# Attention prologue on the tensor engine, the sync engine's interleaved context and key-row loads, and the list of load semaphores

A Trainium2 kernel in raw Bass, reviewed for correctness before it was run.

## The reference

~~~python
import numpy as np
import jax
import jax.numpy as jnp
def _softmax(x, axis=-1):
    return jax.nn.softmax(x, axis=axis)
def _gelu(x):
    return jax.nn.gelu(x, approximate=True)
def _silu(x):
    return jax.nn.silu(x)
def _sigmoid(x):
    return jax.nn.sigmoid(x)
def _layernorm(x, axis=-1, eps=1e-05):
    m = jnp.mean(x, axis=axis, keepdims=True)
    v = jnp.var(x, axis=axis, keepdims=True)
    return (x - m) / jnp.sqrt(v + eps)
def _scatter_add(tgt, idx, src, axis=0):
    return tgt.at[idx].add(src)
def _segment_sum(src, seg, n):
    return jax.ops.segment_sum(src, seg, n)
kernel_name = 'mk_perceiver_d1_seqx_r8_a4fb94'
def setup_inputs(seed: int=0):
    np.random.seed(seed)
    _w = jnp.asarray
    def _rec_inputs():
        import jax
        import jax.numpy as jnp
        _rk = jax.random.key(seed)
        x = -0.0002928 + 1 * jax.random.normal(jax.random.fold_in(_rk, 1), (4, 128, 128), jnp.float32)
        _lenS = 128 - jax.random.randint(jax.random.fold_in(_rk, 7), (4,), 0, max(1, 128 // 4) + 1, jnp.int32)
        _lenS2 = 2048 - jax.random.randint(jax.random.fold_in(_rk, 8), (4,), 0, max(1, 2048 // 4) + 1, jnp.int32)
        _ctx_1024P = jax.random.normal(jax.random.fold_in(_rk, 11), (4, 16, 128), jnp.float32)
        _ctx_1024c = jax.random.dirichlet(jax.random.fold_in(_rk, 511), 0.3 * jnp.ones((16,), jnp.float32), (4, 2048))
        _ctx_1024t = jnp.einsum('bsk,bkd->bsd', _ctx_1024c, _ctx_1024P)
        _ctx_1024t = _ctx_1024t * jax.lax.rsqrt(jnp.mean(jnp.square(_ctx_1024t)) + 1e-12) * 0.953939
        ctx_1024 = -1.39393e-06 + 0.999914 * (_ctx_1024t + 0.3 * jax.random.normal(jax.random.fold_in(_rk, 611), (4, 2048, 128), jnp.float32))
        _validS = jnp.arange(128)[None, :] < _lenS[:, None]
        _validS2 = jnp.arange(2048)[None, :] < _lenS2[:, None]
        _causal = jnp.tril(jnp.ones((128, 128), dtype=bool))
        mask_1x1xSxS2_ff0 = jnp.where(jnp.ones((1, 1, 128, 2048), dtype=bool), 0.0, -1000000000.0).astype(jnp.float32)
        return (x, ctx_1024, mask_1x1xSxS2_ff0)
    x, ctx_1024, mask_1x1xSxS2_ff0 = _rec_inputs()
    def _L0_xattn_setup():
        import jax, jax.numpy as jnp
        import numpy as np
        D_MODEL = 128
        N_HEADS = 16
        HEAD_DIM = D_MODEL // N_HEADS
        key = jax.random.key(seed)
        ks = jax.random.split(key, 12)
        B, S = (2, 256)
        s = 1.0 / np.sqrt(D_MODEL)
        return {'Q': jax.random.normal(ks[0], (B, S, D_MODEL), jnp.float32), 'K': jax.random.normal(ks[1], (B, S, D_MODEL), jnp.float32), 'V': jax.random.normal(ks[2], (B, S, D_MODEL), jnp.float32), 'mask': jnp.zeros((1, 1, S, S), jnp.float32), 'Wq': jax.random.normal(ks[3], (D_MODEL, D_MODEL), jnp.float32) * s, 'bq': jnp.zeros((D_MODEL,), jnp.float32), 'Wk': jax.random.normal(ks[4], (D_MODEL, D_MODEL), jnp.float32) * s, 'bk': jnp.zeros((D_MODEL,), jnp.float32), 'Wv': jax.random.normal(ks[5], (D_MODEL, D_MODEL), jnp.float32) * s, 'bv': jnp.zeros((D_MODEL,), jnp.float32), 'Wo': jax.random.normal(ks[6], (D_MODEL, D_MODEL), jnp.float32) * s, 'bo': jnp.zeros((D_MODEL,), jnp.float32)}
    _L0_xattn_all = _L0_xattn_setup()
    _L0_xattn_in = {k: v for k, v in _L0_xattn_all.items() if k in ('Wq', 'bq', 'Wk', 'bk', 'Wv', 'bv', 'Wo', 'bo')}
    del _L0_xattn_all
    def _L0_attn_setup():
        import jax, jax.numpy as jnp
        import numpy as np
        import math
        EPS_A = 0.0001
        EPS = 1e-12
        def _l2_bounded(W, bound=1.0):
            sigma = jnp.linalg.svd(W, compute_uv=False)[0]
            return W / jnp.maximum(sigma / bound, 1.0)
        B, T, D = (4, 512, 128)
        N, D_out = (128, 128)
        key = jax.random.key(seed)
        ks = jax.random.split(key, 4)
        u = jax.random.normal(ks[0], (B, T, D), jnp.float32)
        W_in = 0.02 * jax.random.normal(ks[1], (N, D), jnp.float32)
        W_out = 0.02 * jax.random.normal(ks[2], (D_out, N), jnp.float32)
        Wp = 0.02 * jax.random.normal(ks[3], (3 * N, D), jnp.float32)
        bp = jnp.zeros((3 * N,), jnp.float32)
        rho, delta0 = (0.99, 1.0)
        alpha0 = -math.log(rho) / delta0
        alpha_log = jnp.full((N,), math.log(math.expm1(alpha0)), jnp.float32)
        delta_bias = jnp.full((N,), math.log(math.expm1(delta0)), jnp.float32)
        log_gamma = jnp.array(0.0, jnp.float32)
        return dict(u=u, W_in=W_in, W_out=W_out, Wp=Wp, bp=bp, alpha_log=alpha_log, delta_bias=delta_bias, log_gamma=log_gamma)
    _L0_attn_all = _L0_attn_setup()
    _L0_attn_in = {k: v for k, v in _L0_attn_all.items() if k in ('W_in', 'W_out', 'Wp', 'bp', 'alpha_log', 'delta_bias', 'log_gamma')}
    del _L0_attn_all
    def _L0_ffn_setup():
        import jax, jax.numpy as jnp
        import numpy as np
        def _binarize(w):
            alpha = jax.lax.stop_gradient(jnp.mean(jnp.abs(w), axis=1, keepdims=True))
            bw = alpha * jnp.sign(w)
            return w + jax.lax.stop_gradient(bw - w)
        key = jax.random.key(seed)
        k1, k2, k3, k4, k5 = jax.random.split(key, 5)
        D, H = (128, 512)
        x = jax.random.normal(k1, (64, 196, D), dtype=jnp.float32)
        w1 = jax.random.normal(k2, (H, D), dtype=jnp.float32) * 0.02
        b1 = jax.random.normal(k3, (H,), dtype=jnp.float32) * 0.02
        w2 = jax.random.normal(k4, (D, H), dtype=jnp.float32) * 0.02
        b2 = jax.random.normal(k5, (D,), dtype=jnp.float32) * 0.02
        return {'x': x, 'w1': w1, 'b1': b1, 'w2': w2, 'b2': b2}
    _L0_ffn_all = _L0_ffn_setup()
    _L0_ffn_in = {k: v for k, v in _L0_ffn_all.items() if k in ('w1', 'b1', 'w2', 'b2')}
    del _L0_ffn_all
    return {'x': x, 'ctx_1024': ctx_1024, 'mask_1x1xSxS2_ff0': mask_1x1xSxS2_ff0, 'L0_xattn_Wq': _L0_xattn_in['Wq'], 'L0_xattn_bq': _L0_xattn_in['bq'], 'L0_xattn_Wk': _L0_xattn_in['Wk'], 'L0_xattn_bk': _L0_xattn_in['bk'], 'L0_xattn_Wv': _L0_xattn_in['Wv'], 'L0_xattn_bv': _L0_xattn_in['bv'], 'L0_xattn_Wo': _L0_xattn_in['Wo'], 'L0_xattn_bo': _L0_xattn_in['bo'], 'L0_attn_W_in': _L0_attn_in['W_in'], 'L0_attn_W_out': _L0_attn_in['W_out'], 'L0_attn_Wp': _L0_attn_in['Wp'], 'L0_attn_bp': _L0_attn_in['bp'], 'L0_attn_alpha_log': _L0_attn_in['alpha_log'], 'L0_attn_delta_bias': _L0_attn_in['delta_bias'], 'L0_attn_log_gamma': _L0_attn_in['log_gamma'], 'L0_ffn_w1': _L0_ffn_in['w1'], 'L0_ffn_b1': _L0_ffn_in['b1'], 'L0_ffn_w2': _L0_ffn_in['w2'], 'L0_ffn_b2': _L0_ffn_in['b2']}
def reference(x, ctx_1024, mask_1x1xSxS2_ff0, L0_xattn_Wq, L0_xattn_bq, L0_xattn_Wk, L0_xattn_bk, L0_xattn_Wv, L0_xattn_bv, L0_xattn_Wo, L0_xattn_bo, L0_attn_W_in, L0_attn_W_out, L0_attn_Wp, L0_attn_bp, L0_attn_alpha_log, L0_attn_delta_bias, L0_attn_log_gamma, L0_ffn_w1, L0_ffn_b1, L0_ffn_w2, L0_ffn_b2):
    import jax
    import jax.numpy as jnp
    def _L0_xattn_ref(Q, K, V, mask, Wq, bq, Wk, bk, Wv, bv, Wo, bo):
        import jax, jax.numpy as jnp
        import numpy as np
        D_MODEL = 128
        N_HEADS = 16
        HEAD_DIM = D_MODEL // N_HEADS
        B, Sq, _ = Q.shape
        Sk = K.shape[1]
        q = (Q @ Wq.T + bq).reshape(B, Sq, N_HEADS, HEAD_DIM).transpose(0, 2, 1, 3)
        k = (K @ Wk.T + bk).reshape(B, Sk, N_HEADS, HEAD_DIM).transpose(0, 2, 1, 3)
        v = (V @ Wv.T + bv).reshape(B, Sk, N_HEADS, HEAD_DIM).transpose(0, 2, 1, 3)
        scores = jnp.einsum('bhqd,bhkd->bhqk', q, k) / jnp.sqrt(jnp.asarray(HEAD_DIM, q.dtype))
        scores = scores + mask
        attn = jax.nn.softmax(scores, axis=-1)
        out = jnp.einsum('bhqk,bhkd->bhqd', attn, v)
        out = out.transpose(0, 2, 1, 3).reshape(B, Sq, D_MODEL)
        return out @ Wo.T + bo
    def _L0_attn_ref(u, W_in, W_out, Wp, bp, alpha_log, delta_bias, log_gamma):
        import jax, jax.numpy as jnp
        import numpy as np
        import math
        EPS_A = 0.0001
        EPS = 1e-12
        def _l2_bounded(W, bound=1.0):
            sigma = jnp.linalg.svd(W, compute_uv=False)[0]
            return W / jnp.maximum(sigma / bound, 1.0)
        Win_n = _l2_bounded(W_in)
        Wout_n = _l2_bounded(W_out)
        u_scaled = jnp.exp(log_gamma) * jnp.einsum('btd,nd->btn', u, Win_n)
        raw = jnp.einsum('btd,kd->btk', u, Wp) + bp
        delta_raw, b_raw, c_raw = jnp.split(raw, 3, axis=-1)
        delta = jax.nn.softplus(delta_raw + delta_bias)
        alpha = jax.nn.softplus(alpha_log)
        a = jnp.minimum(jnp.exp(-delta * alpha), 1.0 - EPS_A)
        b = jnp.tanh(b_raw)
        c = jnp.tanh(c_raw)
        p = a * a + c * c
        r = b * b
        q = a * b
        disc = (p - r) * (p - r) + 4.0 * q * q
        lam_max = 0.5 * (p + r + jnp.sqrt(disc + EPS))
        sigma = jnp.sqrt(lam_max + EPS)
        scale = jnp.maximum(sigma, 1.0)
        a = a / scale
        b = b / scale
        c = c / scale
        bu = b * u_scaled
        def combine(left, right):
            a1, b1 = left
            a2, b2 = right
            return (a2 * a1, a2 * b1 + b2)
        a_p, b_p = jax.lax.associative_scan(combine, (a, bu), axis=1)
        z_bt = jnp.concatenate([jnp.zeros_like(b_p[:, :1]), b_p[:, :-1]], axis=1)
        y_hat = c * z_bt
        y = jnp.einsum('btn,on->bto', y_hat, Wout_n)
        return y
    def _L0_ffn_ref(x, w1, b1, w2, b2):
        import jax, jax.numpy as jnp
        import numpy as np
        def _binarize(w):
            alpha = jax.lax.stop_gradient(jnp.mean(jnp.abs(w), axis=1, keepdims=True))
            bw = alpha * jnp.sign(w)
            return w + jax.lax.stop_gradient(bw - w)
        bw1 = _binarize(w1)
        h = jnp.einsum('bsd,hd->bsh', x, bw1) + b1
        h = jax.nn.gelu(h, approximate=False)
        bw2 = _binarize(w2)
        out = jnp.einsum('bsh,dh->bsd', h, bw2) + b2
        return out
    x = x + _L0_xattn_ref(_layernorm(x, axis=-1), ctx_1024, ctx_1024, mask_1x1xSxS2_ff0, L0_xattn_Wq, L0_xattn_bq, L0_xattn_Wk, L0_xattn_bk, L0_xattn_Wv, L0_xattn_bv, L0_xattn_Wo, L0_xattn_bo)
    x = x + _L0_attn_ref(_layernorm(x, axis=-1), L0_attn_W_in, L0_attn_W_out, L0_attn_Wp, L0_attn_bp, L0_attn_alpha_log, L0_attn_delta_bias, L0_attn_log_gamma)
    x = x + _L0_ffn_ref(_layernorm(x, axis=-1), L0_ffn_w1, L0_ffn_b1, L0_ffn_w2, L0_ffn_b2)
    return x
_drawn_inputs = setup_inputs
def setup_inputs(seed=0):
    import zlib
    import numpy as np
    out = dict(_drawn_inputs(seed))
    spreads = {'L0_xattn_bq': (0.0, 0.376),
     'L0_xattn_bk': (0.0, 0.8),
     'L0_xattn_bv': (0.0, 0.1),
     'L0_xattn_bo': (0.0, 0.1),
     'L0_attn_bp': (0.0, 0.8),
     'L0_attn_alpha_log': (-4.595119953155518, 0.6),
     'L0_attn_delta_bias': (0.5413248538970947, 0.6)}
    factors = {'L0_attn_W_in': 5.559,
     'L0_attn_W_out': 5.318,
     'L0_attn_Wp': 5.494,
     'L0_ffn_b1': 8.0,
     'L0_ffn_b2': 3.169}
    for name, (base, spread) in spreads.items():
        noise = np.random.default_rng([zlib.crc32(name.encode()), seed]).standard_normal(out[name].shape)
        drawn = base * np.exp(spread * noise) if base else spread * noise
        out[name] = jnp.asarray(drawn.astype(out[name].dtype))
    for name, factor in factors.items():
        out[name] = (out[name] * factor).astype(out[name].dtype)
    return out
~~~

## The kernel before

This version passed the check below.

Parts that the change does not touch are left out, as marked.

~~~python
import concourse.bass as bass
from concourse import mybir
from contextlib import ExitStack
import math
F32 = mybir.dt.float32
BF16 = mybir.dt.bfloat16
I32 = mybir.dt.int32
ALU = mybir.AluOpType
ACT = mybir.ActivationFunctionType
AX = mybir.AxisListType
P = 128
HEAD_COLS = 9
SQUARINGS = 24
SQ_PERIOD = 3
TINY = 1e-30
LN_EPS = 1e-5
EPS = 1e-12
EPS_A = 1e-4
def perceiver_block(nc, x, ctx_in, mask, Wq, bq, Wk, bk, Wv, bv, Wo, bo, W_in, W_out, Wp, bp,
                    alpha_log, delta_bias, log_gamma, w1, b1, w2, b2, ident_in, gather_in, head_rows_in, out):
    B, T, D = x.shape
    KEYS = ctx_in.shape[1]
    HEADS = 16
    HD = D // HEADS
    PAIRS = HEADS // 2
    CHUNKS = KEYS // 512
    KT = KEYS // P
    HID = w1.shape[0]
    HB = HID // P
    TOK = B * T
    UNITS = PAIRS * CHUNKS
    LEAD = 8
    assert (T, D, CHUNKS, B, HD) == (128, 128, 4, 4, 8)
    K_BLOCKS = (0, 1, 2, 0, 1, 0)
    Q_BLOCKS = (0, 0, 0, 1, 1, 2)
    MAX_ROW = 16 * len(Q_BLOCKS)
    BK, BQ, BV, ALPHA, DBIAS, BP0, B1_0, VECS = 0, 1, 2, 3, 4, 5, 8, 12
    ctx = ExitStack()
    with ctx:
        def sb(name, shape, dt=F32):
            return ctx.enter_context(nc.sbuf_tensor(name, shape, dt))
        sems = {}
        def sem(name):
            sems[name] = ctx.enter_context(nc.semaphore(name))
            return sems[name]
        ident = sb("ident", [P, P])
        ident_bf = sb("ident_bf", [P, P], BF16)
        head_rows = sb("head_rows", [P, 2])
        gather = sb("gather", [P, 2 * HEAD_COLS])
        ones = sb("ones", [P, P])
        x_sb = sb("x_sb", [P, B, D])
# ... lines 52 to 57 left out
        W_IN, W_OUT, W_P, W_Q, W_O = 0, 1, 2, 5, 6
        w1T = sb("w1T", [P, HB, P])
        w2T = sb("w2T", [P, HB, D])
        vec_nat = sb("vec_nat", [VECS, P])
        vec = sb("vec", [P, VECS])
        log_gain = sb("log_gain", [P, 1])
        bo_rows = sb("bo_rows", [P, D])
        b2_rows = sb("b2_rows", [P, D])
# ... lines 66 to 68 left out
        var_eps = sb("var_eps", [P, B])
        rstd = sb("rstd", [P, B])
        neg_half = sb("neg_half", [P, B])
        xn = sb("xn", [P, B, D])
        xnT = sb("xnT", [P, TOK])
        q32 = sb("q32", [P, TOK])
        q_r1 = sb("q_r1", [P, TOK])
        q_parts = sb("q_parts", [P, 3, TOK], BF16)
        q_rows = sb("q_rows", [P, PAIRS, B, 2, T], BF16)
        ctx_buf = sb("ctx_buf", [P, CHUNKS, 4, D])
        ctxT = sb("ctxT", [P, 2, 512])
        k_parts = sb("k_parts", [P, 3, B * KEYS], BF16)
        k_r1 = sb("k_r1", [P, 2, 512])
        v_all = sb("v_all", [P, B * KT, HEADS * HEAD_COLS])
        k_rows = sb("k_rows", [P, 4, KEYS], BF16)
        q_max = sb("q_max", [P, 2, 2, T], BF16)
        v_now = sb("v_now", [P, 2, KT, 2 * HEAD_COLS])
        pmax = sb("pmax", [P, 2, 2, CHUNKS])
        negmax = sb("negmax", [P, 2, 2])
        nm_r1 = sb("nm_r1", [P, 2, 2])
        max_cols = sb("max_cols", [P, 2, 2, P], BF16)
        probs = sb("probs", [P, 4, 2, 512])
        oT_sb = sb("oT_sb", [P, 2, P])
        rden = sb("rden", [P, 2, 2])
        o_nat = w1_nat
        mask_sb = sb("mask_sb", [P, KEYS])
        mask_abs = sb("mask_abs", [P, 3])
        mask_flag_f = sb("mask_flag_f", [1, 1])
        mask_flag = sb("mask_flag", [1, 1], I32)
        gram = sb("gram", [P, 2, P])
        power = sb("power", [P, 2, 2, P])
        sq_junk = sb("sq_junk", [P, 2, P])
        fro = sb("fro", [P, 2])
        fro_inv = sb("fro_inv", [P, 2])
        ray = sb("ray", [P, 4])
        norm_inv = sb("norm_inv", [P, 2])
        ray_all = sb("ray_all", [P, 4])
        sv = sb("sv", [P, 12])
        w_abs = sb("w_abs", [P, HB + 1])
        ps = ctx.enter_context(nc.psum_tensor("ps", [P, 8, 512], F32))
        q_both = probs[:, 0:2, :, :].rearrange("p a b n -> p (a b n)").bitcast(BF16).rearrange(
            "p (i n) -> p i n", n=TOK)
        w_sgn = probs[:, 2, :, :].rearrange("p b (i n) -> p (b i) n", n=P)
        w_bin = probs[:, 3, :, :].rearrange("p b (i n) -> p (b i) n", n=P)
        gates = k_parts[:, :, :].rearrange("p a n -> p (a n)")[:, 0:18 * 2 * TOK].bitcast(F32).rearrange(
            "p (i n) -> p i n", n=TOK)
        (SP_ABS, SP_EXP, SP_LN, G_B, G_C, G_R, G_CC, G_A0, DELTA, U_S, G_A, G_Q, G_P, G_D, G_CS, G_S, G_L, G_INV
         ) = (gates[:, i, :] for i in range(18))
        STATE = q32[:, :]
        q_dram = nc.dram_tensor("q_parts_dram", (P, 3, TOK), BF16, kind="Internal").ap()
        ld = {n: sem("ld_" + n) for n in ("ident", "x", "kv", "vec_qk", "vec", "ssm", "w", "head_rows", "mlp", "mask", "rows", "gather", "log_gain", "wp")}
        ctx_loaded = [sem(f"ctx_loaded{c}") for c in range(CHUNKS)]
        ctx_turned = sem("ctx_turned")
        ctxT_ready = sem("ctxT_ready")
        k_done = sem("k_done")
        v_done = sem("v_done")
        k1_ready = sem("k1_ready")
        r1_ready = sem("r1_ready")
        k2_ready = sem("k2_ready")
        k3_ready = sem("k3_ready")
        v_ready = sem("v_ready")
        sq_done = sem("sq_done")
        pow_ready = sem("pow_ready")
        fro_ready = sem("fro_ready")
        fro_summed = sem("fro_summed")
        fro_inv_ready = sem("fro_inv_ready")
        k_rows_loaded = [sem(f"k_rows_loaded{s}") for s in range(4)]
        v_now_ready = sem("v_now_ready")
        scores_ready = sem("scores_ready")
        pmax_ready = sem("pmax_ready")
        negmax_ready = sem("negmax_ready")
        split_step = sem("split_step")
        max_turned = sem("max_turned")
        q_max_ready = sem("q_max_ready")
        keyscores_ready = sem("keyscores_ready")
        probs_ready = sem("probs_ready")
        pv_done = sem("pv_done")
        oT_ready = sem("oT_ready")
        o_turned = sem("o_turned")
        rden_ready = sem("rden_ready")
        o_ready = sem("o_ready")
        stored = sem("stored")
        def once(name):
            return sems[name] if name in sems else sem(name)
        def wait(eng, s, value):
            if isinstance(value, int) and value <= 0:
                return
            eng.wait_ge(s, value)
        def hold(eng, s, value):
            wait(eng, s, value)
            if not isinstance(value, int):
                eng.sem_inc(once("passed_a_hold"))
        def chunk_before(b, c, lag):
            if c >= lag:
                return b, c - lag
            return None if isinstance(b, int) and b == 0 else (b - 1, c - lag + CHUNKS)
        def loop_batches(eng, body):
            body(0)
            with eng.Fori(1, B - 1) as b:
                body(b)
            body(B - 1)
        HALF = TOK // 2
        halves = (range(0, B // 2), range(B // 2, B))
        TURN, PROJ = 2, 1
        RAW_DELTA, RAW_BC, RAW_U = 3, 0, 1
        Y, HIDDEN, OUT = 3, 0, 3
        def bank(h, i):
            return ps[:, 4 * h + i, :]
        def cols(h):
            return slice(HALF * h, HALF * h + HALF)
        block = ctx.enter_context(nc.Block())
        @block.sync
        def _(sp):
            def load_ctx(b, c):
                if not isinstance(b, int) or b > 0:
                    wait(sp, ctx_turned, 4 * (b - 1) + c + 1)
                sp.dma_start(ctx_buf[:, c, :, :],
                             ctx_in[bass.ds(b, 1), 512 * c:512 * c + 512, :].rearrange(
                                 "b (p j) d -> p (b j) d", j=4)).then_inc(ctx_loaded[c], 16)
            sp.dma_start(w_kv[:, 0, :], Wk).then_inc(ld["kv"], 16)
            load_ctx(0, 0)
            sp.dma_start(w_kv[:, 1, :], Wv).then_inc(ld["kv"], 16)
            sp.dma_start(w_nat[:, W_IN, :], W_in).then_inc(ld["ssm"], 16)
            sp.dma_start(w_nat[:, W_OUT, :], W_out).then_inc(ld["ssm"], 16)
            load_ctx(0, 1)
            sp.dma_start(x_sb[:, :, :], x.rearrange("b t d -> t b d")).then_inc(ld["x"], 16)
            load_ctx(0, 2)
            load_ctx(0, 3)
            for v, at in ((bv, BV), (alpha_log, ALPHA), (delta_bias, DBIAS), (bp, BP0), (b1, B1_0)):
                n = v.shape[0] // P
                sp.dma_start(vec_nat[at:at + n, :], v.rearrange("(a p) -> a p", p=P)).then_inc(ld["vec"], 16)
            sp.dma_start(w_nat[:, W_P:W_P + 3, :], Wp.rearrange("(a p) d -> p a d", p=P)).then_inc(ld["wp"], 16)
            sp.dma_start(w_nat[:, W_Q, :], Wq).then_inc(ld["w"], 16)
            sp.dma_start(w_nat[:, W_O, :], Wo).then_inc(ld["w"], 16)
            load_ctx(1, 0)
            sp.dma_start(w1_nat[:, :, :], w1.rearrange("(a p) d -> p a d", p=P)).then_inc(ld["mlp"], 16)
            sp.dma_start(w2_nat[:, :], w2).then_inc(ld["mlp"], 16)
            def load_pair(b, p, blocks=range(len(K_BLOCKS))):
                slot = p % 4
                wait(sp, keyscores_ready, 2 * CHUNKS * (PAIRS * b + p - 3))
                for block in blocks:
                    part = K_BLOCKS[block]
                    sp.dma_start(k_rows[16 * block:16 * block + 16, slot, :],
                                 k_parts[16 * p:16 * p + 16, part, bass.ds(b * KEYS, KEYS)]
                                 ).then_inc(k_rows_loaded[slot], 16)
            for c in range(1, CHUNKS):
                load_ctx(1, c)
            sp.dma_start(mask_sb[:, :], mask.rearrange("a b q k -> (a b q) k")).then_inc(ld["mask"], 16)
            load_ctx(2, 0)
            sp.wait_ge(once("q_parts_ready"), 1)
            sp.dma_start(q_dram, q_parts[:, :, :]).then_inc(once("q_stored"), 16)
            load_ctx(2, 1)
            sp.wait_ge(once("q_stored"), 16)
            for block, part in enumerate(Q_BLOCKS):
                sp.dma_start(q_both[16 * block:16 * block + 16, :, :],
                             q_dram[:, part, :].rearrange("(p r) n -> r p n", r=16)).then_inc(once("q_loaded"), 16)
            half = len(K_BLOCKS) // 2
            sp.wait_ge(once("k_pads_ready"), 1)
            sp.dma_start(k_rows[MAX_ROW:P, 2:4, :], k_rows[MAX_ROW:P, 0:2, :]).then_inc(once("k_pads_copied"), 16)
            for n in range(2 * CHUNKS, B * CHUNKS):
                if n > 2 * CHUNKS + 1:
                    load_ctx(n // CHUNKS, n % CHUNKS)
                i = n - 2 * CHUNKS
                if i == 0:
                    sp.wait_ge(k3_ready, CHUNKS)
                load_pair(0, i // 2, range(half * (i % 2), half * (i % 2) + half))
            def pairs(b, first=0):
                sp.wait_ge(k3_ready, CHUNKS * b + CHUNKS)
                for p in range(first, PAIRS):
                    load_pair(b, p)
            pairs(0, 4)
            with sp.Fori(1, B) as b:
                pairs(b)
            for h in range(2):
                sp.wait_ge(once("out_ready"), h + 1)
                sp.dma_start(out[2 * h:2 * h + 2, :, :].rearrange("b t d -> t b d"), xn[:, 2 * h:2 * h + 2, :]
                             ).then_inc(stored, 16)
            sp.wait_ge(stored, 32)
        @block.tensor
        def _(pe):
            pe.wait_ge(ld["ident"], 16)
            def turn(dst, src):
                return pe.transpose(dst, src, ident[:, :])
            pe.wait_ge(ld["kv"], 32)
            for i in range(2):
                turn(ps[:, 1, P * i:P * i + P], w_kv[:, i, :])
            pe.wait_ge(ld["vec_qk"], 32)
            pe.transpose(ps[:, 1, 2 * P:2 * P + 2], vec_nat[0:2, :], ident[0:2, 0:2]).then_inc(once("kv_turned"), 1)
            def turn_ctx(b, c):
                n = 4 * b + c
                wait(pe, ctxT_ready, n)
                pe.wait_ge(ctx_loaded[c], 16 * b + 16)
                for j in range(4):
                    t = turn(ps[:, 0, P * j:P * j + P], ctx_buf[:, c, j, :])
                t.then_inc(ctx_turned, 1)
            def project_k(b, c):
                n = 4 * b + c
                pe.wait_ge(ctxT_ready, n + 1)
                wait(pe, k1_ready, n - 1)
                wait(pe, r1_ready, n - 1)
                pe.matmul(ps[:, 2 + c % 2, :], kvT[:, 0, :], ctxT[:, c % 2, :], start=True, stop=True
                          ).then_inc(k_done, 1)
            def project_v(b, c):
                wait(pe, v_ready, 4 * b + c - 1)
                for j in range(4):
                    t = pe.matmul(ps[:, 4 + c % 2, P * j:P * j + P], ctxT[:, c % 2, P * j:P * j + P], kvT[:, 1, :],
                                  start=True, stop=True)
                t.then_inc(v_done, 1)
            def square(b, at):
                k, norms = 6 * b + at, 2 * b + at // SQ_PERIOD
                if at % SQ_PERIOD == 0:
                    pe.wait_ge(fro_ready, 2 * norms + 2)
                    pe.matmul(ps[:, 7, 0:2], ones[:, :], fro[:, :], start=True, stop=True
                              ).then_inc(fro_summed, 1)
                pe.wait_ge(pow_ready, k + 1)
# ... lines 284 to 306 left out
            def extra_first(b, c):
                if c == 0:
                    pe.wait_ge(once("kvT_ready"), 1)
                    pe.wait_ge(ld["wp"], 16)
                    turn_weights(0, 4, once("w_turned"))
                elif c == 1:
                    pe.wait_ge(once("wT_ready"), 1)
                    pe.wait_ge(ld["w"], 32)
                    pe.wait_ge(ld["vec"], 16 * 5)
                    pe.transpose(ps[:, 1, 3 * P:3 * P + VECS], vec_nat[:, :], ident[0:VECS, 0:VECS])
                    turn_weights(4, 3, once("w_turned"))
                elif c == 2:
# ... lines 319 to 326 left out
            def extra_last(b, c):
# ... lines 328 to 336 left out
                elif c == 2:
                    pe.wait_ge(once("w2T_ready"), 1)
                    pe.wait_ge(once("mask_abs_ready"), 1)
                    turn(ps[0:1, 1, 0:P], mask_abs[:, 0:1]).then_inc(once("mask_turned"), 1)
            pe.wait_ge(ld["ssm"], 32)
            for w in range(2):
                t = pe.matmul(ps[:, 6, P * w:P * w + P], w_nat[:, w, :], w_nat[:, w, :], start=True, stop=True)
# ... lines 344 to 358 left out
            def mask_query(bank, c):
                pe.matmul(ps[:, bank, :], ident[:, :], mask_sb[:, 512 * c:512 * c + 512].rearrange(
                    "q (p j) -> q j p", j=4), start=True, stop=False)
            def mask_key(dst, c, j, first):
                keys = mask_sb[:, 512 * c:512 * c + 512].rearrange("q (p j) -> q j p", j=4)
                pe.matmul(dst, keys[:, j, :], ident[:, :], start=first, stop=False, skip_group_check=True)
            def scores(b, u, masked):
                p, c = divmod(u, CHUNKS)
                slot = p % 4
                if c == 0:
                    pe.wait_ge(k_rows_loaded[slot], 16 * len(K_BLOCKS) * (2 * b + p // 4 + 1))
                wait(pe, pmax_ready, UNITS * b + u - 1)
                bank = 2 * (u % 2)
                if masked:
                    for h in range(2):
                        mask_query(bank + h, c)
                for h in range(2):
                    t = pe.matmul(ps[:, bank + h, :], q_rows[:, p, bass.ds(b, 1), h, :].rearrange("r b q -> r (b q)"),
                                  k_rows[:, slot, 512 * c:512 * c + 512], start=not masked, stop=True)
                t.then_inc(scores_ready, 1)
            def turn_max(b, p):
                pe.wait_ge(split_step, 4 * (PAIRS * b + p) + 4)
                wait(pe, o_ready, PAIRS * b + p - 1)
                for h in range(2):
                    t = pe.matmul(ps[:, 6 + p % 2, 128 + P * h:128 + P * h + P], max_cols[:, p % 2, h, :],
                                  ident_bf[:, :], start=True, stop=True)
                t.then_inc(max_turned, 1)
            def keyscores(b, u, masked):
                p, c = divmod(u, CHUNKS)
                if c == 0:
                    pe.wait_ge(q_max_ready, PAIRS * b + p + 1)
                for half in range(2):
                    wait(pe, probs_ready, 2 * (UNITS * b + u) - 1 + half)
                    for j in (2 * half, 2 * half + 1):
                        dst = ps[:, 4 + half, 2 * P * (j % 2):2 * P * (j % 2) + 2 * P]
                        if masked:
                            for h in range(2):
                                mask_key(dst[:, P * h:P * h + P], c, j, j % 2 == 0 and h == 0)
                        at = 512 * c + P * j
                        t = pe.matmul(dst, k_rows[:, p % 4, at:at + P],
                                      q_max[:, p % 2, :, :].rearrange("r h q -> r (h q)"),
                                      start=not masked, stop=True, skip_group_check=masked)
                    t.then_inc(keyscores_ready, 1)
            def pv(b, u):
                p, c = divmod(u, CHUNKS)
                if c == 0:
                    pe.wait_ge(v_now_ready, PAIRS * b + p + 1)
                    wait(pe, o_ready, PAIRS * b + p - 1)
                    pe.wait_ge(q_max_ready, PAIRS * b + p + 1)
                pe.wait_ge(probs_ready, 2 * (UNITS * b + u) + 2)
                for j in range(4):
                    for h in range(2):
                        at = 32 * (2 * (j % 2) + h)
                        t = pe.matmul(ps[at:at + HEAD_COLS, 6 + p % 2, 0:P],
                                      v_now[:, p % 2, 4 * c + j, HEAD_COLS * h:HEAD_COLS * h + HEAD_COLS],
                                      probs[:, c, j // 2, P * (2 * (j % 2) + h):P * (2 * (j % 2) + h) + P],
                                      start=(c == 0 and j < 2), stop=(c == CHUNKS - 1 and j >= 2))
                t.then_inc(pv_done, 1)
            def turn_out(b, p):
                pe.wait_ge(oT_ready, PAIRS * b + p + 1)
                pe.matmul(ps[:, 6 + p % 2, 384:384 + 2 * HEAD_COLS], oT_sb[:, p % 2, :], gather[:, :],
                          start=True, stop=True).then_inc(o_turned, 1)
            def attend(masked):
                for u in range(2):
                    scores(0, u, masked)
                pe.wait_ge(once("ray_ready"), 4)
                pe.matmul(ps[:, 7, 0:4], ones[:, :], ray[:, :], start=True, stop=True
                          ).then_inc(once("ray_summed"), 1)
                for u in range(2, 6):
                    scores(0, u, masked)
                pe.wait_ge(once("out_banks_zeroed"), 1)
                turn_max(0, 0)
                for u in range(6, LEAD - 1):
                    scores(0, u, masked)
                pe.wait_ge(v_ready, B * CHUNKS)
                keyscores(0, 0, masked)
                scores(0, LEAD - 1, masked)
                pe.wait_ge(once("out_banks_zeroed"), 2)
                def batch(b):
                    last = isinstance(b, int) and b == B - 1
                    first = isinstance(b, int) and b == 0
                    for u in range(UNITS):
                        p, c = divmod(u, CHUNKS)
                        if u + 1 < UNITS:
                            keyscores(b, u + 1, masked)
                        elif not last:
                            keyscores(b + 1, 0, masked)
                        if u + LEAD < UNITS:
                            scores(b, u + LEAD, masked)
                        elif not last:
                            scores(b + 1, u + LEAD - UNITS, masked)
                        if c == 0 and p > 0:
                            turn_out(b, p - 1)
                        elif c == 0 and not first:
                            turn_out(b - 1, PAIRS - 1)
                        pv(b, u)
                        if c == 1 and p + 1 < PAIRS:
                            turn_max(b, p + 1)
                        elif c == 1 and not last:
                            turn_max(b + 1, 0)
                loop_batches(pe, batch)
                turn_out(B - 1, PAIRS - 1)
            pe.wait_ge(k1_ready, B * CHUNKS)
            pe.wait_ge(r1_ready, B * CHUNKS)
            pe.wait_ge(once("w2T_ready"), 1)
            pe.wait_ge(once("q_rows_ready"), 2 * CHUNKS)
            pe.wait_ge(once("k_pads_copied"), 16)
            pe.wait_ge(once("ident_bf_ready"), 1)
            pe.wait_ge(ld["gather"], 16)
            pe.wait_ge(once("q_pads_ready"), 2)
            with pe.If(any_mask > 0):
                attend(True)
            with pe.Else():
                attend(False)
            pe.wait_ge(o_ready, B * PAIRS)
            def turn_half(h, src, s):
                for b in halves[h]:
                    t = turn(bank(h, TURN)[:, P * (b % 2):P * (b % 2) + P], src[:, b, :])
                t.then_inc(s, 1)
            def by_token(h, at, lhsT, rhs, s):
                for b in halves[h]:
                    t = pe.matmul(bank(h, at)[:, P * (b % 2):P * (b % 2) + P], lhsT[:, P * b:P * b + P], rhs,
                                  start=True, stop=True)
                t.then_inc(s, 1)
            for h in range(2):
                turn_half(h, o_nat, once("oN_turned"))
            for h in range(2):
# ... lines 486 to 524 left out
        def _(act):
            act.dma_start(ident[:, :], ident_in).then_inc(ld["ident"], 16)
            rows = lambda v: v.rearrange("(a p) -> a p", p=P)
            for v, at in ((bk, BK), (bq, BQ)):
                act.dma_start(vec_nat[at:at + 1, :], rows(v)).then_inc(ld["vec_qk"], 16)
            def copy(dst, src, s, n=1):
                act.activation(dst, src, ACT.Copy).then_inc(s, n)
            act.wait_ge(once("kv_turned"), 1)
            copy(kvT[:, :, :].rearrange("p a d -> p (a d)"), ps[:, 1, 0:2 * P], once("vec_ready"))
            copy(vec[:, 0:2], ps[:, 1, 2 * P:2 * P + 2], once("kvT_ready"))
            def copy_ctx(b, c):
                n = 4 * b + c
# ... lines 537 to 539 left out
            def first_k(b, c):
                hold(act, k_done, 4 * b + c + 1)
                act.activation(k_parts[:, 0, bass.ds(b * KEYS + 512 * c, 512)], ps[:, 2 + c % 2, :], ACT.Identity,
                               bias=vec[:, BK:BK + 1]).then_inc(k1_ready, 1)
            def second_k(b, c):
                hold(act, r1_ready, 4 * b + c + 1)
# ... lines 546 to 560 left out
            def extra_first(c):
# ... lines 562 to 564 left out
                elif c == 2:
                    act.wait_ge(once("w_turned"), 2)
                    copy(wT[:, 4:7, :].rearrange("p a d -> p (a d)"), ps[:, 1, 0:3 * P], once("vec_ready"))
                    copy(vec[:, 2:VECS], ps[:, 1, 3 * P + 2:3 * P + VECS], once("wT_ready"))
                elif c == 3:
                    act.wait_ge(once("xn_turned"), 1)
# ... lines 571 to 586 left out
            second_k(B - 1, CHUNKS - 1)
            act.wait_ge(ld["log_gain"], 16)
            act.activation(sv[:, 0:1], vec[:, ALPHA:ALPHA + 1], ACT.Abs).then_inc(once("alpha_step"), 1)
            act.wait_ge(once("alpha_step"), 1)
            act.activation(sv[:, 1:2], sv[:, 0:1], ACT.Exp, scale=-1.0).then_inc(once("alpha_step"), 1)
            act.wait_ge(once("alpha_step"), 2)
            act.activation(sv[:, 2:3], sv[:, 1:2], ACT.Ln, bias=1.0).then_inc(once("alpha_step"), 1)
            act.activation(sv[:, 3:4], log_gain[:, :], ACT.Exp).then_inc(once("alpha_step"), 1)
            def exp_unit(b, u):
                c = u % CHUNKS
# ... lines 597 to 616 left out
            for h in range(2):
                act.wait_ge(once("oN_turned"), h + 1)
                act.activation(xnT[:, cols(h)], bank(h, TURN)[:, 0:HALF], ACT.Identity, bias=vec[:, BV:BV + 1]
                               ).then_inc(once("oNT_ready"), 1)
            for h in range(2):
# ... lines 622 to 634 left out
            for h in range(2):
                act.wait_ge(once("ssm_done"), 2 + h + 1)
                for i, gate in enumerate((G_B, G_C)):
                    act.activation(gate[:, cols(h)], bank(h, RAW_BC)[:, HALF * i:HALF * i + HALF], ACT.Tanh,
                                   bias=vec[:, BP0 + 1 + i:BP0 + 2 + i]).then_inc(once("tanh_ready"), 1)
            for h in range(2):
                act.wait_ge(once("delta_ready"), h + 1)
# ... lines 642 to 659 left out
            for h in range(2):
                for i in range(HB):
                    act.wait_ge(once("h_done"), 2 * h + i // 2 + 1)
                    act.activation(probs[:, i, 0, cols(h)], bank(h, HIDDEN + i // 2)[:, HALF * (i % 2):HALF * (i % 2) + HALF],
                                   ACT.Gelu, bias=vec[:, B1_0 + i:B1_0 + i + 1]).then_inc(once("gelu_ready"), 1)
        @block.gpsimd
        def _(gp):
# ... lines 667 to 671 left out
            def root_inv_halves(name):
                for h in range(2):
                    two = slice(2 * h, 2 * h + 2)
                    gp.wait_ge(once(name + "_var"), h + 1)
                    gp.tensor_tensor(rstd[:, two], var_eps[:, two], neg_half[:, two], ALU.pow
                                     ).then_inc(once(name + "_rstd"), 1)
            gp.dma_start(head_rows[:, :], head_rows_in).then_inc(ld["head_rows"], 16)
            spread = lambda v: v.rearrange("(a n) -> a n", a=1).broadcast_to((P, D))
            gp.dma_start(bo_rows[:, :], spread(bo)).then_inc(ld["rows"], 16)
            gp.dma_start(b2_rows[:, :], spread(b2)).then_inc(ld["rows"], 16)
            gp.dma_start(log_gain[:, :], log_gamma.broadcast_to((P, 1))).then_inc(ld["log_gain"], 16)
            gp.dma_start(gather[:, :], gather_in).then_inc(ld["gather"], 16)
            gp.memset(q_rows[:, :, :, :, :].rearrange("r p b h q -> r (p b h q)").bitcast(F32), 0.0
                      ).then_inc(once("q_pads_ready"), 1)
# ... lines 686 to 690 left out
            def third(b, c):
# ... lines 692 to 694 left out
                gp.tensor_tensor(k_parts[:, 2, keys], k_r1[:, c % 2, :], k_parts[:, 1, keys], ALU.subtract
                                 ).then_inc(k3_ready, 1)
            w_halves = ((slice(0, HB), w1_nat[:, :, :].rearrange("p a d -> p (a d)")), (slice(HB, 2 * HB), w2_nat[:, :]))
            flat = lambda t, sl: t[:, sl, :].rearrange("p a d -> p (a d)")
            def binarise(c, half):
                sl, nat = w_halves[half]
                step = once("w_bin_step")
                if c == 0:
                    gp.wait_ge(once("w_neg_ready"), 2)
                    gp.tensor_tensor(flat(w_sgn, sl), flat(w_sgn, sl), flat(w_bin, sl), ALU.subtract).then_inc(step, 1)
                elif c == 1:
                    gp.wait_ge(step, half + 1)
                    gp.wait_ge(once("w_abs_ready"), 2)
                    if half == 0:
                        a = w_abs[:, 0:HB].unsqueeze(2).broadcast_to((P, HB, D))
                    else:
                        a = w_abs[:, HB:HB + 1].unsqueeze(2).broadcast_to((P, HB, D))
                    gp.tensor_tensor(w_bin[:, sl, :], w_sgn[:, sl, :], a, ALU.mult).then_inc(step, 1)
                elif c == 2:
                    gp.wait_ge(step, 2 + half + 1)
                    gp.tensor_tensor(flat(w_bin, sl), flat(w_bin, sl), nat, ALU.subtract).then_inc(step, 1)
                else:
                    gp.wait_ge(step, 4 + half + 1)
                    gp.tensor_tensor(flat(w_bin, sl), flat(w_bin, sl), nat, ALU.add).then_inc(once("w_bin_ready"), 1)
            for c in range(CHUNKS):
                third(0, c)
                if c < 2:
                    for b in range(2 * c, 2 * c + 2):
                        gp.wait_ge(ld["rows"], 32)
                        gp.tensor_tensor(x_bo[:, b, :], x_sb[:, b, :], bo_rows[:, :], ALU.add
                                         ).then_inc(once("x_bo_ready"), 1)
# ... lines 726 to 771 left out
        def _(dve):
# ... lines 773 to 791 left out
            def split_q():
                dve.wait_ge(once("q_done"), 1)
                dve.tensor_scalar(q32[:, :], ps[:, 1, :], vec[:, BQ:BQ + 1], 1.0 / math.sqrt(HD), ALU.add, ALU.mult
                                  ).then_inc(once("q_step"), 1)
                dve.wait_ge(once("q_step"), 1)
# ... lines 797 to 804 left out
            def weight_means():
                dve.wait_ge(ld["mlp"], 32)
                dve.tensor_reduce(w_abs[:, 0:HB], w1_nat[:, :, :], AX.X, ALU.add, apply_absolute_value=True
                                  ).then_inc(once("w_abs_step"), 1)
# ... lines 809 to 815 left out
            def weight_signs():
                flat = lambda t, half: t[:, HB * half:HB * half + HB, :].rearrange("p a d -> p (a d)")
                for half, nat in enumerate((w1_nat[:, :, :].rearrange("p a d -> p (a d)"), w2_nat[:, :])):
                    dve.tensor_scalar(flat(w_sgn, half), nat, 0.0, None, ALU.is_gt)
                    dve.tensor_scalar(flat(w_bin, half), nat, 0.0, None, ALU.is_lt).then_inc(once("w_neg_ready"), 1)
            def mask_magnitude(half):
                dve.wait_ge(ld["mask"], 16)
                dve.tensor_reduce(mask_abs[:, 1 + half:2 + half], mask_sb[:, KEYS // 2 * half:KEYS // 2 * (half + 1)],
                                  AX.X, ALU.max, apply_absolute_value=True).then_inc(once("mask_half"), 1)
                if half == 1:
                    dve.wait_ge(once("mask_half"), 2)
                    dve.tensor_tensor(mask_abs[:, 0:1], mask_abs[:, 1:2], mask_abs[:, 2:3], ALU.max
# ... lines 828 to 834 left out
            def rest_k(b, c):
                n = 4 * b + c
                keys = bass.ds(b * KEYS + 512 * c, 512)
                dve.wait_ge(k1_ready, n + 1)
                wait(dve, k3_ready, n - 1)
                wait(dve, k2_ready, n - 1)
                dve.scalar_tensor_tensor(k_r1[:, c % 2, :], ps[:, 2 + c % 2, :], vec[:, BK:BK + 1],
                                         k_parts[:, 0, keys], ALU.add, ALU.subtract).then_inc(r1_ready, 1)
            def sum_squares(slot):
# ... lines 844 to 869 left out
            def spread_q(c):
                pairs = slice(2 * c, 2 * c + 2)
                dve.wait_ge(once("q_loaded"), 16 * len(Q_BLOCKS))
                for h in range(2):
                    dve.tensor_scalar(q_rows[0:MAX_ROW, pairs, :, h, :].rearrange("r p b q -> r (p b) q"),
                                      q_both[0:MAX_ROW, pairs, :].rearrange("r p (b q) -> r (p b) q", b=B),
                                      head_rows[0:MAX_ROW, h:h + 1], None, ALU.mult).then_inc(once("q_rows_ready"), 1)
            def prep(b, extra, early=lambda c: None):
                at = 0
# ... lines 879 to 888 left out
            def extra_first(b, c):
# ... lines 890 to 892 left out
                elif c == 1:
                    dve.wait_ge(ld["ident"], 16)
                    dve.tensor_copy(ident_bf[:, :], ident[:, :]).then_inc(once("ident_bf_ready"), 1)
                    weight_means()
                elif c == 2:
# ... lines 898 to 908 left out
            sum_squares(0)
            dve.wait_ge(ld["head_rows"], 16)
            dve.wait_ge(once("q_pads_ready"), 1)
            prep(0, extra_first)
# ... lines 913 to 996 left out
            dve.memset(q_r1[:, :].rearrange("p (b t) -> p b t", b=B)[:, :, 0:1], 0.0
                       ).then_inc(once("first_step_ready"), 1)
            dve.tensor_scalar(sv[:, 6:7], vec[:, ALPHA:ALPHA + 1], 0.0, sv[:, 2:3], ALU.max, ALU.add
                              ).then_inc(once("small_step"), 1)
            dve.wait_ge(once("small_step"), 1)
            dve.tensor_scalar(sv[:, 4:5], sv[:, 6:7], -1.0, None, ALU.mult).then_inc(once("small_ready"), 1)
            dve.tensor_tensor(sv[:, 5:6], vec[:, BP0:BP0 + 1], vec[:, DBIAS:DBIAS + 1], ALU.add
                              ).then_inc(once("small_ready"), 1)
            dve.wait_ge(once("norm_ready"), 1)
# ... lines 1006 to 1099 left out
_INS = ['x', 'ctx_1024', 'mask_1x1xSxS2_ff0', 'L0_xattn_Wq', 'L0_xattn_bq', 'L0_xattn_Wk', 'L0_xattn_bk',
# ... lines 1101 to 1103 left out
def kernel(**inputs):
# ... lines 1105 to 1107 left out
    from concourse.bass_utils import run_bass_kernel_spmd as _run
    gather = _np.zeros((P, 2 * HEAD_COLS), _np.float32)
    for tile in range(4):
        for m in range(HEAD_COLS):
            gather[32 * tile + m, HEAD_COLS * (tile % 2) + m] = 1.0
    head_rows = (_np.arange(P)[:, None] // 8 % 2 == _np.arange(2)[None, :]).astype(_np.float32)
    consts = {"ident": _np.eye(P, dtype=_np.float32), "gather": gather, "head_rows": head_rows}
    nc = _bacc.Bacc("TRN2", target_bir_lowering=False, num_devices=1)
    arrays, args = {}, []
    for name in _INS + list(consts):
# ... lines 1118 to 1121 left out
        args.append(nc.dram_tensor(f"in_{name}_dram", a.shape, _mybir.dt.from_np(a.dtype),
                                   kind="ExternalInput").ap())
    args.append(nc.dram_tensor("out_0_dram", (4, 128, 128), _mybir.dt.float32, kind="ExternalOutput").ap())
# ... lines 1125 to 1128 left out
~~~

## The change

The change tidies the start of the attention phase. The tensor engine now issues all eight lead score units, then waits for the value projection and issues the first transposed key scores, instead of placing the eighth score unit behind them. The sync engine's loop that mixes the last context loads with the first key-row loads is rewritten over a zero-based index, with its one wait hoisted in front. The load semaphores are listed in a more natural order over two lines.

~~~diff
--- before.py
+++ after.py
@@ -115,9 +115,10 @@
         (SP_ABS, SP_EXP, SP_LN, G_B, G_C, G_R, G_CC, G_A0, DELTA, U_S, G_A, G_Q, G_P, G_D, G_CS, G_S, G_L, G_INV
          ) = (gates[:, i, :] for i in range(18))
         STATE = q32[:, :]
         q_dram = nc.dram_tensor("q_parts_dram", (P, 3, TOK), BF16, kind="Internal").ap()
-        ld = {n: sem("ld_" + n) for n in ("ident", "x", "kv", "vec_qk", "vec", "ssm", "w", "head_rows", "mlp", "mask", "rows", "gather", "log_gain", "wp")}
+        ld = {n: sem("ld_" + n) for n in ("ident", "x", "kv", "vec_qk", "vec", "ssm", "w", "wp", "head_rows", "mlp",
+                                          "mask", "rows", "gather", "log_gain")}
         ctx_loaded = [sem(f"ctx_loaded{c}") for c in range(CHUNKS)]
         ctx_turned = sem("ctx_turned")
         ctxT_ready = sem("ctxT_ready")
         k_done = sem("k_done")
@@ -221,17 +222,15 @@
             sp.wait_ge(once("q_stored"), 16)
             for block, part in enumerate(Q_BLOCKS):
                 sp.dma_start(q_both[16 * block:16 * block + 16, :, :],
                              q_dram[:, part, :].rearrange("(p r) n -> r p n", r=16)).then_inc(once("q_loaded"), 16)
-            half = len(K_BLOCKS) // 2
             sp.wait_ge(once("k_pads_ready"), 1)
             sp.dma_start(k_rows[MAX_ROW:P, 2:4, :], k_rows[MAX_ROW:P, 0:2, :]).then_inc(once("k_pads_copied"), 16)
-            for n in range(2 * CHUNKS, B * CHUNKS):
-                if n > 2 * CHUNKS + 1:
-                    load_ctx(n // CHUNKS, n % CHUNKS)
-                i = n - 2 * CHUNKS
-                if i == 0:
-                    sp.wait_ge(k3_ready, CHUNKS)
+            half = len(K_BLOCKS) // 2
+            sp.wait_ge(k3_ready, CHUNKS)
+            for i in range(2 * CHUNKS):
+                if i > 1:
+                    load_ctx(2 + i // CHUNKS, i % CHUNKS)
                 load_pair(0, i // 2, range(half * (i % 2), half * (i % 2) + half))
             def pairs(b, first=0):
                 sp.wait_ge(k3_ready, CHUNKS * b + CHUNKS)
                 for p in range(first, PAIRS):
@@ -427,13 +426,12 @@
                 for u in range(2, 6):
                     scores(0, u, masked)
                 pe.wait_ge(once("out_banks_zeroed"), 1)
                 turn_max(0, 0)
-                for u in range(6, LEAD - 1):
+                for u in range(6, LEAD):
                     scores(0, u, masked)
                 pe.wait_ge(v_ready, B * CHUNKS)
                 keyscores(0, 0, masked)
-                scores(0, LEAD - 1, masked)
                 pe.wait_ge(once("out_banks_zeroed"), 2)
                 def batch(b):
                     last = isinstance(b, int) and b == B - 1
                     first = isinstance(b, int) and b == 0
~~~

## The check

The check is the build for the chip, then a run in the instruction-level simulator with its race detector on. The run must end, and the outputs must be finite and agree with the reference within bounds. The ways it can end:

A. it passes
B. a data race: two accesses to the same memory (SBUF, PSUM or DRAM) that nothing orders, a PSUM bank conflict among them
C. a semaphore race: a wait that different increments can meet, or an increment or clear that is not ordered with a wait and can change what the wait sees
D. deadlock or hang: instructions wait on each other for ever, whether the build finds the cycle, the simulator stops, or the run times out
E. NaN or inf turns up in an output or on the way
F. wrong values: finite, but they differ from the reference by more than the check allows
G. a read of memory that was never written or still holds another tile's data, or an access out of bounds
H. the build refuses the kernel: no space, an operand or instruction that the hardware rules do not allow, or a check of the builder such as low-precision accumulation
I. the chip stops the program with an error

## The review, before the run

**Tensor prologue, the only real reordering.** The order was scores(6), wait `v_ready`, keyscores(0), scores(7). It is now scores(6), scores(7), wait `v_ready`, keyscores(0).

- scores(0,7) has p=1, c=3, so it does not repeat the `k_rows_loaded` wait. scores(0,4) has already waited for 16·6·1 = 96 on slot 1, which covers all of pair 1.
- It writes banks 2 and 3 (`bank = 2 * (u % 2)`). The last user is scores(0,5), and `wait(pe, pmax_ready, UNITS * b + u - 1)` asks for 6, so units 0 to 5 have been reduced. K projections used the same banks, and the waits for `k1_ready` and `r1_ready` at B·CHUNKS precede the branch.
- keyscores(0,0) writes banks 4 and 5, which held the V projections. Its guard `pe.wait_ge(v_ready, B * CHUNKS)` still stands directly before it. scores(7) does not touch those banks, so it needs no such guard.
- `q_max_ready` ≥ 1 is still waited inside keyscores. `turn_max(0, 0)`, which feeds it, is still issued earlier, after `out_banks_zeroed` ≥ 1. The second `out_banks_zeroed` wait still precedes the first `pv`.

**Deadlock.** keyscores(0) now sits behind `pmax_ready` ≥ 6. This hangs only if the Vector engine's reduction of unit 5 waits for something after keyscores(0): `keyscores_ready`, `probs_ready` or `pv_done` of unit 0.

- Scores 0 to 5 are all issued before `turn_max(0,0)`, so the input of that reduction exists.
- Work the Vector engine could do first does not need keyscores(0). The maximum of pair 0 needs units 0 to 3, and the write of q_max needs `max_turned` = 1. The first bank zeroing needs at most the ray sum, which is issued after unit 1.
- The first natural need for attention output is the copy into `oT_sb`, after pv of unit 3. The old loop already required `pmax_ready` ≥ 7 at scores(0,8), before pv(0).
- `v_ready` counts projections issued before the branch, so its producer does not need the attention prologue.

The Vector attention loop is not shown, so this is the least certain place.

**Lost transitive order.** `scores_ready` = 8 no longer implies that the tensor engine passed `q_max_ready` = 1. A consumer that leaned on this could, for instance, touch q_max slot 0 after reducing unit 7 without its own wait. After unit 7 the next work is pair 1's maximum, in slot 1 of `pmax`, `negmax`, `max_cols` and `q_max`. Slot 0 comes back with pair 2, whose scores(8) still follows keyscores(0) and keyscores(1).

**Increment counts.** `scores_ready` still gets one per unit, `keyscores_ready` two per unit, and `max_turned` one per pair. The batch loop still begins at keyscores(0,1) and scores(0,8). Units 0 to 7 are issued once each: 0–1, 2–5, 6–7. Both branches of `any_mask` use the same function. In the masked path each score bank opens and closes its own accumulation group, and keyscores use other banks.

**Sync loop.** With n = 8 + i, `n // CHUNKS` equals `2 + i // CHUNKS` and `n % CHUNKS` equals `i % CHUNKS`. `n > 2 * CHUNKS + 1` equals `i > 1`. The loads are (2,2), (2,3), (3,0) to (3,3), as before. At i = 0 there was no context load, so hoisting `sp.wait_ge(k3_ready, CHUNKS)` leaves the instruction order identical. The loop still loads pairs 0 to 3 in halves, and `pairs(0, 4)` continues. `half` is only defined later, still before its use. The slot reuse wait for p = 4 is still `keyscores_ready` ≥ 8.

**Semaphore list.** Both lists hold the same 14 names. Only allocation order changes, and every use is by name.

**Shapes, dtypes, numerics, uninitialised reads.** No operand, access pattern or arithmetic changes. The two swapped instruction groups have disjoint outputs.

Least trust: the new `pmax_ready` ≥ 6 wait in front of `keyscores(0, 0, masked)`.

A 93%, B 2%, C 1%, D 2%, E 0.3%, F 0.7%, G 0.4%, H 0.4%, I 0.2%.
Forecast: A.

## The result

The version passed the check.

## Which parts matter

Each of these was run through the same check:

- the change without its part at lines 119 to 119 (from `ld = {n: sem("ld_" + n) for n in ("ident", "x", "kv", "vec_qk", "vec",`) of the kernel before: passed the check
- the change without its part at lines 225 to 233 (from `half = len(K_BLOCKS) // 2`) of the kernel before: passed the check
- the change without its part at lines 431 to 431 (from `for u in range(6, LEAD - 1):`) of the kernel before: deadlocked ("DeadlockException: Deadlock detected! / simulate(): machine quiescent with 6 timeline(s) still parked — deadlock: /   core 0 I-406: parked on SemWait { wait: SyncWait { sync_type: semaphore, id: 156, ant_name: Some("out_ready"), wait_mode: sem_ge_imm, wait_value: Some(1), wait_reg: None }, receive_overhead_ns: 0 }")

## Why

**Each lead unit is issued exactly once.** The old prologue issued score units 0–1, 2–5 and 6, then `scores(0, LEAD - 1, masked)` behind the first key scores. The new one issues 0–1, 2–5 and, through `for u in range(6, LEAD):`, 6–7. The batch loop still begins its own score units at 8, from `scores(b, u + LEAD, masked)` with u = 0. So batch 0 gets 32 units, and the four batches raise `scores_ready` 128 times.

The run with the `range` part left out decides how much this count matters. There the old range stops at unit 6, the trailing call is gone, and unit 7 is never issued. `scores_ready` then reaches at most 127, and the run deadlocked.

The printed line names a wait on `out_ready` with value 1. The only wait on it in the printed code is the sync engine's `sp.wait_ge(once("out_ready"), h + 1)` at h = 0.

- That waiter stands after every `load_pair`. The last one, b = 3 and p = 7, needs `keyscores_ready` ≥ 8·(24 + 7 − 3) = 224, which is 28 of 32 pairs.
- On the tensor engine the batch loop comes first, then `pe.wait_ge(o_ready, B * PAIRS)`, then the output stages. `out_ready` presumably follows from those stages.

So the sync engine waits on a result whose producers lie beyond attention, and the stall falls after the key scores of the first 28 pairs. This fits a count that is one short at the end. The other five parked waits are not printed, so the exact instruction that starves is not shown.

**Score banks.** scores(0,7) writes banks 2 and 3, last used by unit 5. `wait(pe, pmax_ready, UNITS * b + u - 1)` asks for 6, so units 0 to 5 are reduced first. Had the early call lost that wait, a matmul would write a bank the Vector engine may still read (not run).

**Key-score banks.** keyscores(0,0) writes banks 4 and 5, which held the V projections. `pe.wait_ge(v_ready, B * CHUNKS)` still stands directly before it. Moving keyscores above that wait would only have taken this explicit wait from in front of it (not run).

**No cycle from the new order.** keyscores(0,0) now follows a wait for `pmax_ready` ≥ 6, where before it followed ≥ 5. The score matmuls of units 0 to 5, and `turn_max(0, 0)`, stand earlier on the tensor engine. The full version ended, so in that run no reduction up to unit 5 needed a key score first.

**Sync loop.** With n = 8 + i, `n // CHUNKS` is `2 + i // CHUNKS`, `n % CHUNKS` is `i % CHUNKS`, and `n > 2 * CHUNKS + 1` is `i > 1`. At i = 0 no context load preceded the wait, so hoisting `sp.wait_ge(k3_ready, CHUNKS)` changes no order. The run without this part passed, as did the one with the old list of names. The other parts need neither. A guard of `i > 0` would have loaded chunk (2, 1) twice and raised `ctx_loaded[1]` 16 too far (not run).

**Not settled.** `setup_inputs` draws a mask of zeros, so the `any_mask > 0` branch was presumably built but not executed. Keeping the trailing `scores` call together with the longer range was not shown as run. Most of the Vector engine's attention code is left out, so its own waits are known only through the runs. Nothing shown gives a timing.

## On a chip

The simulator pass covers one run on these inputs, and a chip run is not shown. The Trainium skill's page "PSUM — Partial Sum Buffer" says that two engines in one bank and quadrant at once raise an error on the chip and may return wrong data, so the `pmax_ready` and `v_ready` waits must hold at any engine speed; the tensor engine's waits are printed, but the increments that meet them are in the parts left out.

## The review in hindsight

The forecast was right. The deciding step was "Units 0 to 7 are issued once each: 0–1, 2–5, 6–7", together with the note that the batch loop still begins at scores(0,8). The run with the longer range left out shows that this count carries the change, because one missing unit deadlocks.

The review placed its least trust in the `pmax_ready` ≥ 6 wait before `keyscores(0, 0, masked)`. The count over the split ranges was the more fragile place, though the review closed it correctly.

It rewrote the sync loop's indices with numbers and found the instruction order identical, and the run without that part agrees. One small gap: it says of the branches "Both branches of `any_mask` use the same function" but does not note that the reference draws a zero mask, so a pass says little about the masked branch.

## What to carry to other kernels

When a peeled iteration is folded back into a loop, write out the index ranges of the prologue and of the steady loop, and check that each unit is issued once and only once. The new bound and the removed call are one edit: here the removal without the longer range deadlocked. The wait a tool prints in such a hang may stand far downstream, so compare the total of increments with the last wait. For a pure reindexing, substitute the old index for the new and compare the instruction order, guards included.
